# A change to a kernel

A Trainium2 kernel in raw Bass. Each change is traced through the code before it is run; then its result is given, and at the end why.

## The inputs

From the reference program:

~~~python
kernel_name = 'mk_decoder_postln_d1_seqx_r4_2cb7d6'
~~~

The reference program's inputs, by name, type and shape:

~~~text
x: float32 [2, 512, 512]
ctx_2048: float32 [2, 1024, 512]
L0_attn_wq_codes: float32 [512, 2048]
L0_attn_wq_scales: float32 [16, 2048]
L0_attn_bq: float32 [2048]
L0_attn_wk_codes: float32 [512, 2048]
L0_attn_wk_scales: float32 [16, 2048]
L0_attn_bk: float32 [2048]
L0_attn_wv_codes: float32 [512, 2048]
L0_attn_wv_scales: float32 [16, 2048]
L0_attn_bv: float32 [2048]
L0_attn_wo_codes: float32 [2048, 512]
L0_attn_wo_scales: float32 [64, 512]
L0_attn_bo: float32 [512]
L0_xattn_W_qkv: float32 [1536, 512]
L0_xattn_W_o: float32 [512, 512]
L0_xattn_beta_q: float32 []
L0_xattn_beta_k: float32 []
L0_xattn_gate: float32 []
L0_xattn_log_tau: float32 []
L0_ffn_w_gate_up: float32 [4096, 512]
L0_ffn_w_down: float32 [512, 2048]
~~~

## The kernel

This version passes the check below. Parts that the changes do not touch are left out, as marked.

~~~python
from contextlib import ExitStack
import concourse.bass as bass
from concourse import mybir
F32 = mybir.dt.float32
F32R = mybir.dt.float32r
BF16 = mybir.dt.bfloat16
ALU = mybir.AluOpType
ACT = mybir.ActivationFunctionType
AX = mybir.AxisListType.X
NB, S, D = 2, 512, 512
NH, HD = 16, 128
SC = float(HD) ** -0.5
NK = 1024
TOPK = 54
NM = 16
EPS = 1e-5
class Queue:
    def __init__(self, sem):
        self.sem = sem
        self.items = []
        self.n = 0
    def add(self, fn, waits, inc):
        if inc:
            self.n += 1
        self.items.append((waits, fn, inc))
        return (self.sem, self.n)
    def emit(self, eng):
        reached = {}
        for waits, fn, inc in self.items:
            for sem, v in waits:
                if reached.get(id(sem), 0) < v:
                    reached[id(sem)] = v
                    eng.wait_ge(sem, v)
            if fn is None:
                continue
            ins = fn(eng)
            if inc:
                ins.then_inc(self.sem, 1)
def flat(ws):
    out = []
    for w in ws:
        if w is None:
            continue
        if isinstance(w, list):
            out += flat(w)
        else:
            out.append(w)
    return out
def decoder_layer(nc, xT, xn, wq, sq, wk, sk, wv, sv, wo, so, bqk, bv, bo,
                  xwq, xwo, ctxT, ctxn, scal, wg, wu, wd, out):
    with ExitStack() as top:
        def sem(name):
            return top.enter_context(nc.semaphore(name))
        pe, act, dve, pool = (Queue(sem(n)) for n in ("s_pe", "s_act", "s_dve", "s_pool"))
        sp = Queue(None)
        def op(q, fn, *waits):
            return q.add(fn, flat(waits), True)
        class Slot:
            def __init__(self, name):
                self.sem = sem(name)
                self.n = 0
            def load(self, dst, src, *waits):
                self.n += 1
                s = self.sem
                sp.add(lambda e: e.dma_start(dst, src).then_inc(s, 16), flat(waits), False)
                return (s, 16 * self.n)
        def mm(outp, pairs, *waits, start=True, stop=True):
            ws = flat(waits)
            k = len(pairs)
            for i, (a, b) in enumerate(pairs):
                st, sp_ = start and i == 0, stop and i == k - 1
                last = i == k - 1
                def f(e, a=a, b=b, st=st, sp_=sp_):
                    return e.matmul(outp, a, b, start=st, stop=sp_)
                tok = pe.add(f, ws if i == 0 else [], last)
            return tok
        def three(ah, al, bh, bl):
            return [(al, bh), (ah, bh), (ah, bl)]
        P = [top.enter_context(nc.psum_tensor(f"p{i}", [128, 512], F32)) for i in range(8)]
        def sbt(ctx, name, shape, dt=F32):
            return ctx.enter_context(nc.sbuf_tensor(name, shape, dt))
        acc = sbt(top, "acc", [128, 8, 512])
        ident = sbt(top, "ident", [128, 128])
        bqk_t = sbt(top, "bqk_t", [128, 32])
        bv_t = sbt(top, "bv_t", [128, 16])
        nms = sbt(top, "nms", [128, 4])
        rs = sbt(top, "rs", [128, 4])
        ri = sbt(top, "ri", [128, 4])
        eps_t = sbt(top, "eps_t", [128, 1])
        sc_t = sbt(top, "sc_t", [128, 4])
        cf = sbt(top, "cf", [128, 8])
        st6 = sbt(top, "st6", [128, 8, 6])
        mv = sbt(top, "mv", [128, 8, 2])
        sd = sbt(top, "sd", [128, 8])
        rstd = sbt(top, "rstd", [128, 8])
        m8 = sbt(top, "m8", [128, 2, 8])
# ... lines 97 to 100 left out
        t_id = op(pool, lambda e: e.affine_select(
            out=ident[:, :], in_=ident[:, :], compare_op=ALU.not_equal, fill=1.0, base=0,
            pattern=[[-1, 128]], channel_multiplier=1), t_id0)
        t_eps = op(pool, lambda e: e.memset(eps_t[:, :], EPS))
        R1 = sbt(top, "R1", [128, 3 * 4096], F32R)
        WV = sbt(top, "WV", [128, 2, 4, 512], F32R)
        V = sbt(top, "V", [128, 2, 2, 4, 512], F32R)
        XT = R1[:, 0:8192].rearrange("p (b x k c) -> p b x k c", b=2, x=2, k=4)
        WQK = R1[:, 8192:12288].rearrange("p (s w x k c) -> p s w x k c", s=2, w=2, x=2, k=4)
        ph1 = ExitStack()
        WO = sbt(ph1, "WO", [128, 2, 2, 2, 512], F32R)
        QK = sbt(ph1, "QK", [128, 2, 2, 2, 512], F32R)
        OT = sbt(ph1, "OT", [128, 4, 2, 512], F32R)
        PT = sbt(ph1, "PT", [128, 2, 4, 512], F32R)
        PR = sbt(ph1, "PR", [128, 3, 512])
        RAW = sbt(ph1, "RAW", [128, 4, 512])
        SCL = sbt(ph1, "SCL", [128, 4, 512])
        JK = sbt(ph1, "JK", [128, 2, 512], BF16)
        raw_s = [Slot(f"s_raw{i}") for i in range(4)]
        scl_s = [Slot(f"s_scl{i}") for i in range(4)]
        misc_s = Slot("s_misc")
        acc_s = Slot("s_acc")
        t_b = misc_s.load(bqk_t[:, :], bqk)
        t_b = misc_s.load(bv_t[:, :], bv)
        t_b = misc_s.load(sc_t[:, :], scal)
        T_BIAS = t_b
        raw_free = [None] * 4
        npiece = [0]
        W = {}
        pend = []
        def piece_a(key, hi, lo, src, ssrc, sview, free, em, el):
            n = npiece[0]
            npiece[0] += 1
# ... lines 134 to 148 left out
            pend.append(b)
        def flush():
            while pend:
                pend.pop(0)()
        def prep_qk(j, w, em=None, el=None):
            h, s = j % 16, j % 2
            src, ss = ((wq, sq), (wk, sk))[w]
            hi = WQK[:, s, w, 0].rearrange("p a c -> p (a c)")
            lo = WQK[:, s, w, 1].rearrange("p a c -> p (a c)")
            piece_a(("qk", j, w), hi, lo, src[h], bc8(ss, h), 128, T.get(("proj", j - 2, w)),
                    em or pool, el or pool)
        def bc8(ss, h):
            return ss[:, h * 128:(h + 1) * 128].unsqueeze(1).to_broadcast((16, 8, 128))
        def prep_v(G, kt, em=None, el=None):
            g = G % 4
            ssrc = sv[:, g * 512:(g + 1) * 512].unsqueeze(1).to_broadcast((16, 8, 512))
            piece_a(("v", G), WV[:, 0, kt], WV[:, 1, kt], wv[g, kt], ssrc, 512,
                    T.get(("vproj", G - 1)), em or pool, el or dve)
# ... lines 167 to 171 left out
        T = {}
        bank = [None] * 8
        nf = [0]
        def fbank():
            k = nf[0] % 3
            nf[0] += 1
            return k, P[5 + k][:, :]
        evac = []
        def proj_qk(j, w):
            b, s = j // 16, j % 2
            k, ps = fbank()
            pairs = []
            for kt in range(4):
                pairs += three(WQK[:, s, w, 0, kt], WQK[:, s, w, 1, kt], XT[:, b, 0, kt], XT[:, b, 1, kt])
            t = mm(ps, pairs, W[("qk", j, w)], T[("xt", b)], bank[5 + k])
            T[("proj", j, w)] = t
            bias = bqk_t[:, w * 16 + j % 16:w * 16 + j % 16 + 1]
            hi, lo = QK[:, s, w, 0], QK[:, s, w, 1]
            free = T.get(("S", 4 * (j - 2) + 3))
            th = op(act, lambda e: e.activation(hi, ps, ACT.Identity, bias=bias), t, free, T_BIAS)
            def lo_():
                tl = op(dve, lambda e: e.scalar_tensor_tensor(
                    out=lo, in0=ps, scalar=bias, in1=hi, op0=ALU.add, op1=ALU.subtract), th, free, T_BIAS)
                bank[5 + k] = [th, tl]
                T[("qk", j, w)] = [th, tl]
            evac.append(lo_)
        def proj_v(G, tt):
            b = G // 4
            k, ps = fbank()
            pairs = []
            for kt in range(4):
                c = slice(tt * 128, (tt + 1) * 128)
                pairs += three(XT[:, b, 0, kt, c], XT[:, b, 1, kt, c], WV[:, 0, kt], WV[:, 1, kt])
            t = mm(ps, pairs, W[("v", G)], T[("xt", b)], bank[5 + k])
            if tt == 3:
                T[("vproj", G)] = t
            hi, lo = V[:, G % 2, 0, tt], V[:, G % 2, 1, tt]
            free = T.get(("AV", 4 * (G - 1) - 1))
            th = op(act, lambda e: e.activation(hi, ps, ACT.Copy), t, free)
            def lo_():
                tl = op(dve, lambda e: e.tensor_tensor(lo, ps, hi, ALU.subtract), th, free)
                bank[5 + k] = [th, tl]
                T.setdefault(("v", G), []).extend([th, tl])
            evac.append(lo_)
        def proj_o(p, tt):
            k, ps = fbank()
            pairs = []
# ... lines 219 to 228 left out
                ta = op(dve, lambda e: e.tensor_tensor(a, ps, a, ALU.add), t, T[("acc", r)])
# ... lines 230 to 232 left out
        def scores(i):
            j, qt = divmod(i, 4)
            s = j % 2
            c = slice(qt * 128, (qt + 1) * 128)
            ps = P[i % 2][:, :]
            T[("S", i)] = mm(ps, three(QK[:, s, 0, 0, c], QK[:, s, 0, 1, c], QK[:, s, 1, 0], QK[:, s, 1, 1]),
                             T[("qk", j, 0)], T[("qk", j, 1)], T.get(("exp", i - 2)))
            m = nms[:, i % 4:i % 4 + 1]
            tm = op(dve, lambda e: e.tensor_scalar(JK[:, i % 2, :], ps, -SC, None, ALU.mult, ALU.min, accum_out=m),
                    T[("S", i)], T.get(("max", i - 2)), T.get(("exp", i - 4)))
            T[("max", i)] = tm
        def softexp(i):
            ps = P[i % 2][:, :]
            m = nms[:, i % 4:i % 4 + 1]
            T[("exp", i)] = op(act, lambda e: e.activation(
                PR[:, i % 3, :], ps, ACT.Exp, bias=m, scale=SC, accum_out=rs[:, i % 4:i % 4 + 1]),
                T[("max", i)], T.get(("T", i - 3)), T.get(("rec", i - 4)), T_PR if i < 4 else None)
        def recip(i):
            T[("rec", i)] = op(dve, lambda e: e.reciprocal(ri[:, i % 4:i % 4 + 1], rs[:, i % 4:i % 4 + 1]),
                               T[("exp", i)], T.get(("norm", i - 4)))
        def norm(i):
            p = PR[:, i % 3, :]
            T[("norm", i)] = op(dve, lambda e: e.tensor_scalar(p, p, ri[:, i % 4:i % 4 + 1], None, ALU.mult),
                                T[("rec", i)])
        def transp(i):
            j, qt = divmod(i, 4)
            tp = P[2 + i % 2][:, :]
            free = T.get(("Tev", i - 2))
            for kt in range(4):
                c = slice(kt * 128, (kt + 1) * 128)
                t = pe.add(lambda e, c=c: e.transpose(tp[:, c], PR[:, i % 3, c], ident[:, :]),
                           flat([T[("norm", i)], free, t_id]) if kt == 0 else [], kt == 3)
            T[("T", i)] = t
            c = slice(qt * 128, (qt + 1) * 128)
            tv = tp.rearrange("p (a c) -> p a c", a=4)
            hi, lo = PT[:, 0, :, c], PT[:, 1, :, c]
            fr = T.get(("AV", j - 1))
            th = op(act, lambda e: e.activation(hi, tv, ACT.Copy), t, fr)
            def lo_():
                tl = op(dve, lambda e: e.tensor_tensor(lo, tv, hi, ALU.subtract), th, fr)
                T[("Tev", i)] = [th, tl]
            evac.append(lo_)
        def av(j):
            G, hh = j // 4, j % 4
            c = slice(hh * 128, (hh + 1) * 128)
            pairs = []
            for kt in range(4):
                pairs += three(V[:, G % 2, 0, kt, c], V[:, G % 2, 1, kt, c], PT[:, 0, kt], PT[:, 1, kt])
            ps = P[4][:, :]
            t = mm(ps, pairs, T[("v", G)], [T[("Tev", 4 * j + q)] for q in range(4)], T.get(("ot", j - 1)))
            T[("AV", j)] = t
            bias = bv_t[:, j % 16:j % 16 + 1]
            hi, lo = OT[:, j % 4, 0], OT[:, j % 4, 1]
            fr = T.get(("woproj", j // 2 - 2))
            th = op(act, lambda e: e.activation(hi, ps, ACT.Identity, bias=bias), t, fr, T_BIAS)
            def lo_():
                tl = op(dve, lambda e: e.scalar_tensor_tensor(
                    out=lo, in0=ps, scalar=bias, in1=hi, op0=ALU.add, op1=ALU.subtract), th, fr, T_BIAS)
                T[("ot", j)] = [th, tl]
            evac.append(lo_)
        def evacs():
            while evac:
                evac.pop(0)()
        def load_x(b):
            for kt in range(4):
                n = npiece[0]
                npiece[0] += 1
                k = n % 4
                td = raw_s[k].load(RAW[:, k, :], xT[b][:, kt * 512:(kt + 1) * 512], raw_free[k])
                raw, hi, lo = RAW[:, k, :], XT[:, b, 0, kt], XT[:, b, 1, kt]
                th = op(act, lambda e, raw=raw, hi=hi: e.activation(hi, raw, ACT.Copy), td)
                tl = op(dve, lambda e, raw=raw, hi=hi, lo=lo: e.tensor_tensor(lo, raw, hi, ALU.subtract), th)
                raw_free[k] = tl
                T.setdefault(("xt", b), []).extend([th, tl])
        def ln(r):
            a = acc[:, r]
            t1 = op(dve, lambda e: e.bn_stats(st6[:, r, :], a), T[("acc", r)])
            t2 = op(dve, lambda e: e.bn_aggr(mv[:, r, :], st6[:, r, :]), t1)
            return t2
        def ln_sqrt(b, ts):
            v = mv[:, 4 * b:4 * b + 4, 1]
            t = op(act, lambda e: e.activation(sd[:, 4 * b:4 * b + 4], v, ACT.Sqrt, bias=eps_t[:, 0:1]), ts, t_eps)
            return op(dve, lambda e: e.reciprocal(rstd[:, 4 * b:4 * b + 4], sd[:, 4 * b:4 * b + 4]), t)
        def ln_apply(r, t):
            a = acc[:, r]
            T[("acc", r)] = op(dve, lambda e: e.tensor_scalar(
                a, a, mv[:, r, 0:1], rstd[:, r:r + 1], ALU.subtract, ALU.mult), t)
        def to_T(r, dst, k, free):
            tp = P[k][:, :]
            for kt in range(4):
                c = slice(kt * 128, (kt + 1) * 128)
                t = pe.add(lambda e, c=c: e.transpose(tp[:, c], acc[:, r, c], ident[:, :]),
                           flat([T[("acc", r)], bank[k], t_id]) if kt == 0 else [], kt == 3)
            c = slice((r % 4) * 128, (r % 4 + 1) * 128)
            tv = tp.rearrange("p (a c) -> p a c", a=4)
            hi, lo = dst[:, 0, :, c], dst[:, 1, :, c]
            th = op(act, lambda e: e.activation(hi, tv, ACT.Copy), t, free)
            tl = op(dve, lambda e: e.tensor_tensor(lo, tv, hi, ALU.subtract), th, free)
            bank[k] = [th, tl]
            return [th, tl]
        def layer_norm(b):
            ts = [ln(4 * b + i) for i in range(4)]
            t = ln_sqrt(b, ts)
            for i in range(4):
                ln_apply(4 * b + i, t)
        def layer_norm_each(r):
            t = ln(r)
            v = mv[:, r, 1:2]
            t = op(act, lambda e: e.activation(sd[:, r:r + 1], v, ACT.Sqrt, bias=eps_t[:, 0:1]), t, t_eps)
            t = op(dve, lambda e: e.reciprocal(rstd[:, r:r + 1], sd[:, r:r + 1]), t)
            ln_apply(r, t)
        def piece_s(key, hi, lo, src, free, el=pool):
            n = npiece[0]
            npiece[0] += 1
            k = n % 4
            td = raw_s[k].load(RAW[:, k, :], src, raw_free[k])
            raw = RAW[:, k, :]
            th = op(act, lambda e: e.activation(hi, raw, ACT.Copy), td, free)
            def b():
                tl = op(el, lambda e: e.tensor_tensor(lo, raw, hi, ALU.subtract), th, free)
                raw_free[k] = tl
                T.setdefault(key, []).extend([th, tl])
            pend.append(b)
        XW = WV
        QX = V
        X2T = R1[:, 0:4096].rearrange("p (x k c) -> p x k c", x=2, k=4)
        CT = R1[:, 4096:12288].rearrange("p (k x c) -> p k x c", k=4, x=2)
        def q_proj_tile(b, m, k):
            ps = P[k][:, :]
            c = slice(m * 128, (m + 1) * 128)
            pairs = []
            for kt in range(4):
                pairs += three(XW[:, 0, kt, c], XW[:, 1, kt, c], X2T[:, 0, kt], X2T[:, 1, kt])
            t = mm(ps, pairs, T[("xw",)], T[("x2t", b)], bank[k])
            hi, lo = QX[:, b, 0, m], QX[:, b, 1, m]
            fr = T[("AV", 27 + 4 * b)]
            th = op(act, lambda e: e.activation(hi, ps, ACT.Copy), t, fr)
            tl = op(dve, lambda e: e.tensor_tensor(lo, ps, hi, ALU.subtract), th, fr)
            bank[k] = [th, tl]
            T.setdefault(("qx", b), []).extend([th, tl])
            T[("qlast", b)] = t
        NJ = 32
        load_x(0)
        prep_qk(0, 0, dve, dve)
        prep_qk(0, 1, pool, dve)
        flush()
        for kt in range(4):
            prep_v(0, kt, dve if kt % 2 else pool, dve)
            flush()
        t_acc = acc_s.load(acc[:, :, :], xn)
        t_bo = misc_s.load(PR[:, 2, :], bo.to_broadcast((128, 512)))
        for r in range(8):
            T[("acc", r)] = op(pool, lambda e, r=r: e.tensor_tensor(acc[:, r], acc[:, r], PR[:, 2, :], ALU.add),
                               t_acc, t_bo)
        T_PR = T[("acc", 7)]
        proj_qk(0, 0)
        proj_qk(0, 1)
        evacs()
        for tt in range(4):
            proj_v(0, tt)
            evacs()
        prep_qk(1, 0)
# ... lines 395 to 405 left out
        t2 = op(act, lambda e: e.activation(cf[:, 1:2], lt, ACT.Exp))
# ... lines 407 to 409 left out
        tb = op(dve, lambda e: e.tensor_scalar(cf[:, 5:6], cf[:, 3:4], bq_, None, ALU.mult), t)
        t = op(dve, lambda e: e.scalar_tensor_tensor(out=cf[:, 6:7], in0=cf[:, 4:5], scalar=bk_,
                                                     in1=cf[:, 5:6], op0=ALU.mult, op1=ALU.add), ta, tb)
        T_CF = op(dve, lambda e: e.tensor_scalar(cf[:, 7:8], cf[:, 6:7], cf[:, 1:2], float(D) ** -0.5,
                                                 ALU.mult, ALU.mult), t, t2)
        nct = [0]
        for i in range(4 * NJ):
# ... lines 417 to 420 left out
                proj_qk(j + 1, qt)
            if i + 1 < 4 * NJ:
                norm(i + 1)
            if qt == 0 and j > 0:
                av(j - 1)
            if qt >= 2 and j >= 2:
                proj_o(j // 2 - 1, 2 * (j % 2) + qt - 2)
# ... lines 428 to 430 left out
                    proj_v(g1, j % 4 - 1)
                if (j % 4, qt) == (3, 3):
                    proj_v(g1, 3)
            transp(i)
            if i + 2 < 4 * NJ:
                scores(i + 2)
            evacs()
# ... lines 438 to 448 left out
            for f in todo:
                f()
                while len(pend) > 1:
                    pend.pop(0)()
            if j == 10 and qt == 3:
                flush()
                load_x(1)
            if j == 18:
                if qt == 0:
                    t_ln = [ln(r) for r in range(4)]
                elif qt == 1:
                    t_ln = ln_sqrt(0, t_ln)
                else:
                    ln_apply(2 * qt - 4, t_ln)
                    ln_apply(2 * qt - 3, t_ln)
            if j == 19:
                k, _ = fbank()
                T.setdefault(("x2t", 0), []).extend(to_T(qt, X2T, 5 + k, None))
            if j == 29:
                piece_s(("xw",), XW[:, 0, qt], XW[:, 1, qt], xwq[:, qt], T[("vproj", 7)])
            if j == 31:
                k, _ = fbank()
                q_proj_tile(0, qt, 5 + k)
            if j >= 30 and j * 4 + qt >= 122:
                for u in range(2) if qt >= 2 or j == 31 else ():
                    n = nct[0]
                    if n < 8:
                        nct[0] += 1
                        kt, c = n // 2, slice((n % 2) * 512, (n % 2 + 1) * 512)
                        piece_s(("ct", 0), CT[:, kt, 0, c], CT[:, kt, 1, c], ctxT[0][:, kt, c],
                                T[("proj", 31, 1)])
                        while len(pend) > 1:
                            pend.pop(0)()
        flush()
        av(NJ - 1)
        evacs()
        for tt in range(4):
            proj_o(NJ // 2 - 1, tt)
            evacs()
        ph1.close()
        ends = [(q.sem, q.n) for q in (pe, act, dve, pool)]
        for q in (pe, act, dve, pool, sp):
            q.add(None, ends, False)
        ph2 = ExitStack()
        WF = sbt(ph2, "WF", [128, 4, 2, 512], F32R)
        CN = sbt(ph2, "CN", [128, 2, 2, 512], F32R)
        PX = sbt(ph2, "PX", [128, 2, 8, 512], F32R)
        SX = sbt(ph2, "SX", [128, 4, 1024])
        WX = sbt(ph2, "WX", [128, 2, 1024])
        RW = sbt(ph2, "RW", [128, 4, 512])
        SG = sbt(ph2, "SG", [128, 2, 512])
        OX = X2T
        WD = R1[:, 4096:7168].rearrange("p (s x c) -> p s x c", s=3, x=2)
        X3T = V[:, 0]
        HH = R1[:, 7168:9216].rearrange("p (s x c) -> p s x c", s=2, x=2)
# ... lines 504 to 506 left out
        nr = [0]
        def split(hi, lo, src, free, el=pool):
            k = nr[0] % 4
            nr[0] += 1
            td = rw_s[k].load(RW[:, k, :], src, rw_free[k])
            raw = RW[:, k, :]
            th = op(act, lambda e: e.activation(hi, raw, ACT.Copy), td, free)
            tl = op(el, lambda e: e.tensor_tensor(lo, raw, hi, ALU.subtract), th, free)
            rw_free[k] = tl
            return [th, tl]
        def load_ct(b, free):
            r = []
            for kt in range(4):
                for hf in range(2):
                    c = slice(hf * 512, (hf + 1) * 512)
                    r += split(CT[:, kt, 0, c], CT[:, kt, 1, c], ctxT[b][:, kt, c], free)
            T[("ct", b)] = r
        def xscores(b, qt):
            n = 4 * b + qt
            sl = n % 4
            tk = []
            for hf in range(2):
                k = 2 * (n % 2) + hf
                ps = P[k][:, :]
                c, cc = slice(qt * 128, (qt + 1) * 128), slice(hf * 512, (hf + 1) * 512)
                pairs = []
                for m in range(4):
                    pairs += three(QX[:, b, 0, m, c], QX[:, b, 1, m, c], CT[:, m, 0, cc], CT[:, m, 1, cc])
                t = mm(ps, pairs, T[("qx", b)], T[("ct", b)], bank[k])
                T[("sx", b)] = t
                o = SX[:, sl, cc]
                t = op(act, lambda e, o=o, ps=ps: e.activation(o, ps, ACT.Copy, scale=cf[:, 7:8]), t, T_CF,
                       T.get(("mask", n - 4)))
                bank[k] = t
                tk.append(t)
            T[("s", n)] = tk
        def topk(n):
            s = SX[:, n % 4, :]
            wk_ = WX[:, n % 2, :]
            src, t = s, T[("s", n)]
            tmr = tn = None
            m = m8[:, n % 2, :]
            for r in range(7):
                t = op(dve, lambda e, src=src: e.max(m, src), t, tmr, tn, T.get(("mask", n - 2)))
                if r == 0:
                    tn = op(dve, lambda e: e.tensor_scalar(nmx[:, n:n + 1], m[:, 0:1], -1.0, None, ALU.mult), t)
                yield
                if r < 6:
                    tmr = op(dve, lambda e, src=src: e.match_replace(wk_, m, src, -3.0e38), t,
                             T.get(("TX", n - 2)))
                    src = wk_
                    yield
            te = op(act, lambda e: e.activation(wk_, s, ACT.Exp, bias=nmx[:, n:n + 1]), t, tn)
            yield
            thr = m8[:, n % 2, 5:6]
            tk = op(dve, lambda e: e.scalar_tensor_tensor(out=wk_, in0=s, scalar=thr, in1=wk_, op0=ALU.is_ge,
                                                          op1=ALU.mult, accum_out=rsx[:, n:n + 1]), te)
            T[("mask", n)] = tk
            yield
            t = op(dve, lambda e: e.reciprocal(rix[:, n:n + 1], rsx[:, n:n + 1]), tk)
            T[("px", n)] = op(dve, lambda e: e.tensor_scalar(wk_, wk_, rix[:, n:n + 1], None, ALU.mult), t)
            yield
        def transx(n, ks):
            qt = n % 4
            c = slice(qt * 128, (qt + 1) * 128)
            for hf in range(2):
                k = ks[hf % len(ks)]
                tp = P[k][:, :]
                for a in range(4):
                    cs = slice(hf * 512 + a * 128, hf * 512 + (a + 1) * 128)
                    cd = slice(a * 128, (a + 1) * 128)
                    t = pe.add(lambda e, cs=cs, cd=cd, tp=tp: e.transpose(tp[:, cd], WX[:, n % 2, cs], ident[:, :]),
                               flat([T[("px", n)], bank[k]]) if a == 0 else [], a == 3)
                tv = tp.rearrange("p (a c) -> p a c", a=4)
                hi, lo = PX[:, 0, 4 * hf:4 * hf + 4, c], PX[:, 1, 4 * hf:4 * hf + 4, c]
                fr = T.get(("avx", n // 4 - 1))
                th = op(act, lambda e, hi=hi, tv=tv: e.activation(hi, tv, ACT.Copy), t, fr)
                tl = op(dve, lambda e, hi=hi, lo=lo, tv=tv: e.tensor_tensor(lo, tv, hi, ALU.subtract), th, fr)
                bank[k] = [th, tl]
                T.setdefault(("ptx", n // 4), []).extend([th, tl])
            T[("TX", n)] = t
        cn_free = [None] * 2
        def load_cn(b, kt):
            k = kt % 2
            T[("cn", b, kt)] = split(CN[:, k, 0], CN[:, k, 1], ctxn[b, kt], cn_free[k])
        def avx(b, w_o):
            for kt in range(8):
                for m in range(4):
                    c = slice(m * 128, (m + 1) * 128)
                    t = mm(P[m][:, :], three(CN[:, kt % 2, 0, c], CN[:, kt % 2, 1, c], PX[:, 0, kt], PX[:, 1, kt]),
                           T[("cn", b, kt)], T[("ptx", b)], bank[m] if kt == 0 else None,
                           start=kt == 0, stop=kt == 7)
                    if kt == 7:
                        T[("avm", m)] = t
                cn_free[kt % 2] = t
                if kt + 2 < 8:
                    load_cn(b, kt + 2)
            T[("avx", b)] = t
            ot = []
            for m in range(4):
                hi, lo, ps = OX[:, 0, m], OX[:, 1, m], P[m][:, :]
                fr = T.get(("ox_free",))
                th = op(act, lambda e, hi=hi, ps=ps: e.activation(hi, ps, ACT.Copy), T[("avm", m)], fr)
                tl = op(dve, lambda e, hi=hi, lo=lo, ps=ps: e.tensor_tensor(lo, ps, hi, ALU.subtract), th, fr)
                bank[m] = [th, tl]
                ot += [th, tl]
            for tt in range(4):
                r = 4 * b + tt
                k = 4 + tt % 4
                ps = P[k][:, :]
                c = slice(tt * 128, (tt + 1) * 128)
                pairs = []
                for m in range(4):
                    pairs += three(OX[:, 0, m, c], OX[:, 1, m, c], XW[:, 0, m], XW[:, 1, m])
                t = mm(ps, pairs, w_o, ot, bank[k])
                a = acc[:, r]
                ta = op(dve, lambda e, a=a, ps=ps: e.tensor_tensor(a, ps, a, ALU.add), t, T[("acc", r)])
                bank[k] = ta
                T[("acc", r)] = ta
            T[("ox_free",)] = t
        gu_free = [None] * 2
        wd_free = [None] * 3
        def load_gu(n):
            m, s = n % NM, n % 2
            T[("gu", n)] = [split(WF[:, 2 * s + i, 0], WF[:, 2 * s + i, 1], src, gu_free[s])
                            for i, src in enumerate((wg[m], wu[m]))]
        def load_wd(n):
            T[("wd", n)] = split(WD[:, n % 3, 0], WD[:, n % 3, 1], wd[n % NM], [wd_free[n % 3], T[("sx", 1)]])
        def ffn(b, weave):
            x3 = T[("x3", b)]
            def gu(n):
                m, s = n % NM, n % 2
                tg = []
                for i in range(2):
                    k = 4 + (2 * n + i) % 3
                    ps = P[k][:, :]
                    pairs = []
                    for kt in range(4):
                        c = slice(kt * 128, (kt + 1) * 128)
                        pairs += three(WF[:, 2 * s + i, 0, c], WF[:, 2 * s + i, 1, c], X3T[:, 0, kt], X3T[:, 1, kt])
                    tg.append((mm(ps, pairs, T[("gu", n)][i], x3, bank[k]), ps, k))
                (t0, g, kg), (t1, u, ku) = tg
                T[("x3_free",)] = gu_free[s] = t1
                hf = SG[:, s, :]
                ts = op(act, lambda e: e.activation(hf, g, ACT.Silu), t0, T.get(("hl", n - 2)))
                bank[kg] = ts
                th = op(dve, lambda e: e.tensor_tensor(hf, u, hf, ALU.mult), t1, ts)
                bank[ku] = th
                T[("hf", n)] = th
                fr = T.get(("down", n - 2))
                hi, lo = HH[:, s, 0, :], HH[:, s, 1, :]
                a = op(act, lambda e: e.activation(hi, hf, ACT.Copy), th, fr, T[("sx", 1)])
                c = op(dve, lambda e: e.tensor_tensor(lo, hf, hi, ALU.subtract), a, fr)
                T[("hl", n)] = [a, c]
            def down(n):
                m, s = n % NM, n % 2
                for tt in range(4):
                    c = slice(tt * 128, (tt + 1) * 128)
                    t = mm(P[tt][:, :], three(HH[:, s, 0, c], HH[:, s, 1, c], WD[:, n % 3, 0], WD[:, n % 3, 1]),
                           T[("hl", n)], T[("wd", n)], bank[tt] if m == 0 else None,
                           start=m == 0, stop=m == NM - 1)
                    if m == NM - 1:
                        T[("dn", tt)] = t
                T[("down", n)] = t
                wd_free[n % 3] = t
            for m in range(NM + 1):
                n = NM * b + m
                if m < NM:
                    gu(n)
                if m < NM and n + 2 < 2 * NM:
                    load_gu(n + 2)
                weave(m)
                if m > 0:
                    down(n - 1)
                    if n + 2 < 2 * NM:
                        load_wd(n + 2)
            for tt in range(4):
                r = 4 * b + tt
                a, ps = acc[:, r], P[tt][:, :]
                ta = op(dve, lambda e, a=a, ps=ps: e.tensor_tensor(a, ps, a, ALU.add), T[("dn", tt)], T[("acc", r)])
                bank[tt] = ta
                T[("acc", r)] = ta
        tb = [4, 5]
        def topk_all():
            g = [topk(n) for n in range(8)]
            for _ in range(13):
                next(g[0])
                yield
            for n in range(8):
                next(g[n])
                nx = g[n + 1] if n < 7 else None
                for _ in range(2):
                    if nx:
                        next(nx)
                        yield
                next(g[n])
                if nx:
                    next(nx)
                    yield
                next(g[n])
                transx(n, list(tb))
                yield
                if nx:
                    for _ in range(10):
                        next(nx)
                        yield
        gen = topk_all()
        def run(k):
            for _ in range(k):
                next(gen, None)
        xscores(0, 0)
        layer_norm(1)
        load_cn(0, 0)
        load_cn(0, 1)
        xscores(0, 1)
        run(2)
        T[("x2t", 1)] = []
        for i in range(4):
            T[("x2t", 1)] += to_T(4 + i, X2T, 6 + i % 2, T[("qlast", 0)])
            run(1)
        for m in range(4):
            q_proj_tile(1, m, 6 + m % 2)
            run(2)
        T[("ox_free",)] = T[("qlast", 1)]
        w_o = []
        for kt in range(4):
            w_o += split(XW[:, 0, kt], XW[:, 1, kt], xwo[:, kt], T[("qlast", 1)])
        xscores(0, 2)
        xscores(0, 3)
        load_ct(1, T[("sx", 0)])
        run(5)
        xscores(1, 0)
        run(16)
        xscores(1, 1)
        run(16)
        load_gu(0)
        load_gu(1)
        xscores(1, 2)
        while ("px", 3) not in T:
            run(1)
        avx(0, w_o)
        xscores(1, 3)
        load_wd(0)
        load_wd(1)
        load_wd(2)
        load_cn(1, 0)
        load_cn(1, 1)
        def x3(b):
            T[("x3", b)] = []
            for i in range(4):
                layer_norm_each(4 * b + i)
            for i in range(4):
                T[("x3", b)] += to_T(4 * b + i, X3T, 6 + i % 2, [T.get(("x3_free",)), T[("sx", 0)]])
        x3(0)
        tb[:] = [7]
        def weave(m):
            run(4)
        ffn(0, weave)
        run(1000)
        avx(1, w_o)
        x3(1)
        for i in range(4):
            layer_norm_each(i)
            out_s.load(out[i], acc[:, i], T[("acc", i)])
        ffn(1, lambda m: None)
        for i in range(4, 8):
            layer_norm_each(i)
# ... lines 774 to 778 left out
        def _(e):
            sp.emit(e)
        @block.tensor
        def _(e):
            pe.emit(e)
        @block.vector
        def _(e):
            dve.emit(e)
        @block.scalar
        def _(e):
            act.emit(e)
        @block.gpsimd
        def _(e):
            pool.emit(e)
def kernel(**inputs):
# ... lines 794 to 797 left out
    a = {k: np.asarray(v) for k, v in inputs.items()}
    def qk(w):
        return w.reshape(16, 4, 8, 16, 128).transpose(3, 0, 2, 1, 4).reshape(16, 128, 512)
    def rows(w):
        return w.reshape(4, 128, -1).transpose(1, 0, 2)
    x, ctx = a["x"], a["ctx_2048"]
    gu = a["L0_ffn_w_gate_up"]
    def inner(w):
        return w.reshape(16, 128, 4, 128).transpose(0, 3, 2, 1).reshape(16, 128, 512)
# ... lines 807 to 826 left out
    for name, v in arrays.items():
        v = np.ascontiguousarray(v)
        sent["in_" + name] = v
        args[name] = nc.dram_tensor("in_" + name, v.shape, mb.dt.from_np(v.dtype), kind="ExternalInput").ap()
    args["out"] = nc.dram_tensor("out_x", (8, 128, 512), mb.dt.float32, kind="ExternalOutput").ap()
# ... lines 832 to 835 left out
~~~

## The check

Each version is built for the chip and then run in the instruction-level simulator with its race detector on. The run must end, and the outputs must be finite and agree with the reference within bounds. A version can fail by a data race, a semaphore race, a deadlock, NaN or inf, wrong values, a read of memory that it has not written, or a refusal by the build. The simulator fills memory that was never written with NaN and refuses most reads of bytes that still belong to an earlier tile.

## Change 1, to the kernel above

~~~diff
--- before.py
+++ after.py
@@ -64,7 +64,7 @@
                 s = self.sem
                 sp.add(lambda e: e.dma_start(dst, src).then_inc(s, 16), flat(waits), False)
                 return (s, 16 * self.n)
-        def mm(outp, pairs, *waits, start=True, stop=True):
+        def mm(outp, pairs, *waits, start=True, stop=True, at={}):
             ws = flat(waits)
             k = len(pairs)
             for i, (a, b) in enumerate(pairs):
@@ -72,7 +72,7 @@
                 last = i == k - 1
                 def f(e, a=a, b=b, st=st, sp_=sp_):
                     return e.matmul(outp, a, b, start=st, stop=sp_)
-                tok = pe.add(f, ws if i == 0 else [], last)
+                tok = pe.add(f, (ws if i == 0 else []) + flat(at.get(i, [])), last)
             return tok
         def three(ah, al, bh, bl):
             return [(al, bh), (ah, bh), (ah, bl)]
@@ -86,6 +86,7 @@
         nms = sbt(top, "nms", [128, 4])
         rs = sbt(top, "rs", [128, 4])
         ri = sbt(top, "ri", [128, 4])
+        dm = sbt(top, "dm", [128, 1])
         eps_t = sbt(top, "eps_t", [128, 1])
         sc_t = sbt(top, "sc_t", [128, 4])
         cf = sbt(top, "cf", [128, 8])
@@ -115,6 +116,7 @@
         PR = sbt(ph1, "PR", [128, 3, 512])
         RAW = sbt(ph1, "RAW", [128, 4, 512])
         SCL = sbt(ph1, "SCL", [128, 4, 512])
+        BO = sbt(ph1, "BO", [128, 512])
         JK = sbt(ph1, "JK", [128, 2, 512], BF16)
         raw_s = [Slot(f"s_raw{i}") for i in range(4)]
         scl_s = [Slot(f"s_scl{i}") for i in range(4)]
@@ -183,7 +185,8 @@
             pairs = []
             for kt in range(4):
                 pairs += three(WQK[:, s, w, 0, kt], WQK[:, s, w, 1, kt], XT[:, b, 0, kt], XT[:, b, 1, kt])
-            t = mm(ps, pairs, W[("qk", j, w)], T[("xt", b)], bank[5 + k])
+            xt = T[("xt", b)]
+            t = mm(ps, pairs, W[("qk", j, w)], bank[5 + k], at={3 * a: xt[2 * a:2 * a + 2] for a in range(4)})
             T[("proj", j, w)] = t
             bias = bqk_t[:, w * 16 + j % 16:w * 16 + j % 16 + 1]
             hi, lo = QK[:, s, w, 0], QK[:, s, w, 1]
@@ -202,7 +205,8 @@
             for kt in range(4):
                 c = slice(tt * 128, (tt + 1) * 128)
                 pairs += three(XT[:, b, 0, kt, c], XT[:, b, 1, kt, c], WV[:, 0, kt], WV[:, 1, kt])
-            t = mm(ps, pairs, W[("v", G)], T[("xt", b)], bank[5 + k])
+            wv_ = W[("v", G)]
+            t = mm(ps, pairs, T[("xt", b)], bank[5 + k], at={3 * a: wv_[2 * a:2 * a + 2] for a in range(4)})
             if tt == 3:
                 T[("vproj", G)] = t
             hi, lo = V[:, G % 2, 0, tt], V[:, G % 2, 1, tt]
@@ -246,7 +250,7 @@
             m = nms[:, i % 4:i % 4 + 1]
             T[("exp", i)] = op(act, lambda e: e.activation(
                 PR[:, i % 3, :], ps, ACT.Exp, bias=m, scale=SC, accum_out=rs[:, i % 4:i % 4 + 1]),
-                T[("max", i)], T.get(("T", i - 3)), T.get(("rec", i - 4)), T_PR if i < 4 else None)
+                T[("max", i)], T.get(("T", i - 3)), T.get(("rec", i - 4)))
         def recip(i):
             T[("rec", i)] = op(dve, lambda e: e.reciprocal(ri[:, i % 4:i % 4 + 1], rs[:, i % 4:i % 4 + 1]),
                                T[("exp", i)], T.get(("norm", i - 4)))
@@ -307,8 +311,15 @@
         def ln(r):
             a = acc[:, r]
             t1 = op(dve, lambda e: e.bn_stats(st6[:, r, :], a), T[("acc", r)])
-            t2 = op(dve, lambda e: e.bn_aggr(mv[:, r, :], st6[:, r, :]), t1)
-            return t2
+            return op(dve, lambda e: e.bn_aggr(mv[:, r, :], st6[:, r, :]), t1)
+        def ln_stats(r, st):
+            last = st.pop("last", None)
+            if r is not None:
+                a = acc[:, r]
+                st["last"] = (r, op(dve, lambda e: e.bn_stats(st6[:, r, :], a), T[("acc", r)]))
+            if last:
+                q, tq = last
+                st.setdefault("t", []).append(op(dve, lambda e: e.bn_aggr(mv[:, q, :], st6[:, q, :]), tq))
         def ln_sqrt(b, ts):
             v = mv[:, 4 * b:4 * b + 4, 1]
             t = op(act, lambda e: e.activation(sd[:, 4 * b:4 * b + 4], v, ACT.Sqrt, bias=eps_t[:, 0:1]), ts, t_eps)
@@ -317,24 +328,33 @@
             a = acc[:, r]
             T[("acc", r)] = op(dve, lambda e: e.tensor_scalar(
                 a, a, mv[:, r, 0:1], rstd[:, r:r + 1], ALU.subtract, ALU.mult), t)
-        def to_T(r, dst, k, free):
+        late = {}
+        def bank_free(k):
+            if k in late:
+                late[k]()
+            return bank[k]
+        def deferred(k, f):
+            def g():
+                if late.get(k) is g:
+                    del late[k]
+                    f()
+            late[k] = g
+            return g
+        def to_T(r, dst, k, free, into):
             tp = P[k][:, :]
             for kt in range(4):
                 c = slice(kt * 128, (kt + 1) * 128)
                 t = pe.add(lambda e, c=c: e.transpose(tp[:, c], acc[:, r, c], ident[:, :]),
-                           flat([T[("acc", r)], bank[k], t_id]) if kt == 0 else [], kt == 3)
+                           flat([T[("acc", r)], bank_free(k), t_id]) if kt == 0 else [], kt == 3)
             c = slice((r % 4) * 128, (r % 4 + 1) * 128)
             tv = tp.rearrange("p (a c) -> p a c", a=4)
             hi, lo = dst[:, 0, :, c], dst[:, 1, :, c]
             th = op(act, lambda e: e.activation(hi, tv, ACT.Copy), t, free)
-            tl = op(dve, lambda e: e.tensor_tensor(lo, tv, hi, ALU.subtract), th, free)
-            bank[k] = [th, tl]
-            return [th, tl]
-        def layer_norm(b):
-            ts = [ln(4 * b + i) for i in range(4)]
-            t = ln_sqrt(b, ts)
-            for i in range(4):
-                ln_apply(4 * b + i, t)
+            def lo_():
+                tl = op(dve, lambda e: e.tensor_tensor(lo, tv, hi, ALU.subtract), th, free)
+                bank[k] = [th, tl]
+                into.extend([th, tl])
+            return deferred(k, lo_)
         def layer_norm_each(r):
             t = ln(r)
             v = mv[:, r, 1:2]
@@ -363,7 +383,7 @@
             pairs = []
             for kt in range(4):
                 pairs += three(XW[:, 0, kt, c], XW[:, 1, kt, c], X2T[:, 0, kt], X2T[:, 1, kt])
-            t = mm(ps, pairs, T[("xw",)], T[("x2t", b)], bank[k])
+            t = mm(ps, pairs, T[("xw",)], T[("x2t", b)], bank_free(k))
             hi, lo = QX[:, b, 0, m], QX[:, b, 1, m]
             fr = T[("AV", 27 + 4 * b)]
             th = op(act, lambda e: e.activation(hi, ps, ACT.Copy), t, fr)
@@ -372,19 +392,18 @@
             T.setdefault(("qx", b), []).extend([th, tl])
             T[("qlast", b)] = t
         NJ = 32
+        prep_qk(0, 0, pool, dve)
+        flush()
         load_x(0)
-        prep_qk(0, 0, dve, dve)
         prep_qk(0, 1, pool, dve)
         flush()
         for kt in range(4):
             prep_v(0, kt, dve if kt % 2 else pool, dve)
             flush()
         t_acc = acc_s.load(acc[:, :, :], xn)
-        t_bo = misc_s.load(PR[:, 2, :], bo.to_broadcast((128, 512)))
-        for r in range(8):
-            T[("acc", r)] = op(pool, lambda e, r=r: e.tensor_tensor(acc[:, r], acc[:, r], PR[:, 2, :], ALU.add),
-                               t_acc, t_bo)
-        T_PR = T[("acc", 7)]
+        t_bo = misc_s.load(BO[:, :], bo.to_broadcast((128, 512)))
+        def add_bo(r):
+            T[("acc", r)] = op(pool, lambda e: e.tensor_tensor(acc[:, r], acc[:, r], BO[:, :], ALU.add), t_acc, t_bo)
         proj_qk(0, 0)
         proj_qk(0, 1)
         evacs()
@@ -421,6 +440,8 @@
                 proj_qk(j + 1, qt)
             if i + 1 < 4 * NJ:
                 norm(i + 1)
+            if qt == 3:
+                transp(i)
             if qt == 0 and j > 0:
                 av(j - 1)
             if qt >= 2 and j >= 2:
@@ -431,7 +452,8 @@
                     proj_v(g1, j % 4 - 1)
                 if (j % 4, qt) == (3, 3):
                     proj_v(g1, 3)
-            transp(i)
+            if qt < 3:
+                transp(i)
             if i + 2 < 4 * NJ:
                 scores(i + 2)
             evacs()
@@ -453,6 +475,8 @@
             if j == 10 and qt == 3:
                 flush()
                 load_x(1)
+            if j in (1, 5):
+                add_bo(j - 1 + qt)
             if j == 18:
                 if qt == 0:
                     t_ln = [ln(r) for r in range(4)]
@@ -463,7 +487,7 @@
                     ln_apply(2 * qt - 3, t_ln)
             if j == 19:
                 k, _ = fbank()
-                T.setdefault(("x2t", 0), []).extend(to_T(qt, X2T, 5 + k, None))
+                to_T(qt, X2T, 5 + k, None, T.setdefault(("x2t", 0), []))()
             if j == 29:
                 piece_s(("xw",), XW[:, 0, qt], XW[:, 1, qt], xwq[:, qt], T[("vproj", 7)])
             if j == 31:
@@ -482,9 +506,12 @@
         flush()
         av(NJ - 1)
         evacs()
+        st = {}
         for tt in range(4):
             proj_o(NJ // 2 - 1, tt)
             evacs()
+            ln_stats(4 + tt, st)
+        ln_stats(None, st)
         ph1.close()
         ends = [(q.sem, q.n) for q in (pe, act, dve, pool)]
         for q in (pe, act, dve, pool, sp):
@@ -523,6 +550,9 @@
             T[("ct", b)] = r
         def xscores(b, qt):
             n = 4 * b + qt
+            if ("s", n) in T:
+                return
+            assert n < 4 or ("mask", n - 4) in T
             sl = n % 4
             tk = []
             for hf in range(2):
@@ -532,7 +562,7 @@
                 pairs = []
                 for m in range(4):
                     pairs += three(QX[:, b, 0, m, c], QX[:, b, 1, m, c], CT[:, m, 0, cc], CT[:, m, 1, cc])
-                t = mm(ps, pairs, T[("qx", b)], T[("ct", b)], bank[k])
+                t = mm(ps, pairs, T[("qx", b)], T[("ct", b)], bank_free(k))
                 T[("sx", b)] = t
                 o = SX[:, sl, cc]
                 t = op(act, lambda e, o=o, ps=ps: e.activation(o, ps, ACT.Copy, scale=cf[:, 7:8]), t, T_CF,
@@ -566,35 +596,35 @@
             t = op(dve, lambda e: e.reciprocal(rix[:, n:n + 1], rsx[:, n:n + 1]), tk)
             T[("px", n)] = op(dve, lambda e: e.tensor_scalar(wk_, wk_, rix[:, n:n + 1], None, ALU.mult), t)
             yield
-        def transx(n, ks):
+        def transx(n, hf, k):
             qt = n % 4
             c = slice(qt * 128, (qt + 1) * 128)
-            for hf in range(2):
-                k = ks[hf % len(ks)]
-                tp = P[k][:, :]
-                for a in range(4):
-                    cs = slice(hf * 512 + a * 128, hf * 512 + (a + 1) * 128)
-                    cd = slice(a * 128, (a + 1) * 128)
-                    t = pe.add(lambda e, cs=cs, cd=cd, tp=tp: e.transpose(tp[:, cd], WX[:, n % 2, cs], ident[:, :]),
-                               flat([T[("px", n)], bank[k]]) if a == 0 else [], a == 3)
-                tv = tp.rearrange("p (a c) -> p a c", a=4)
-                hi, lo = PX[:, 0, 4 * hf:4 * hf + 4, c], PX[:, 1, 4 * hf:4 * hf + 4, c]
-                fr = T.get(("avx", n // 4 - 1))
-                th = op(act, lambda e, hi=hi, tv=tv: e.activation(hi, tv, ACT.Copy), t, fr)
-                tl = op(dve, lambda e, hi=hi, lo=lo, tv=tv: e.tensor_tensor(lo, tv, hi, ALU.subtract), th, fr)
+            tp = P[k][:, :]
+            for a in range(4):
+                cs = slice(hf * 512 + a * 128, hf * 512 + (a + 1) * 128)
+                cd = slice(a * 128, (a + 1) * 128)
+                t = pe.add(lambda e, cs=cs, cd=cd: e.transpose(tp[:, cd], WX[:, n % 2, cs], ident[:, :]),
+                           flat([T[("px", n)], bank_free(k)]) if a == 0 else [], a == 3)
+            tv = tp.rearrange("p (a c) -> p a c", a=4)
+            hi, lo = PX[:, 0, 4 * hf:4 * hf + 4, c], PX[:, 1, 4 * hf:4 * hf + 4, c]
+            fr = T.get(("avx", n // 4 - 1))
+            th = op(act, lambda e: e.activation(hi, tv, ACT.Copy), t, fr)
+            T[("TX", n)] = t
+            def lo_():
+                tl = op(dve, lambda e: e.tensor_tensor(lo, tv, hi, ALU.subtract), th, fr)
                 bank[k] = [th, tl]
                 T.setdefault(("ptx", n // 4), []).extend([th, tl])
-            T[("TX", n)] = t
+            return deferred(k, lo_)
         cn_free = [None] * 2
         def load_cn(b, kt):
             k = kt % 2
             T[("cn", b, kt)] = split(CN[:, k, 0], CN[:, k, 1], ctxn[b, kt], cn_free[k])
-        def avx(b, w_o):
+        def avx(b, w_o, between):
             for kt in range(8):
                 for m in range(4):
                     c = slice(m * 128, (m + 1) * 128)
                     t = mm(P[m][:, :], three(CN[:, kt % 2, 0, c], CN[:, kt % 2, 1, c], PX[:, 0, kt], PX[:, 1, kt]),
-                           T[("cn", b, kt)], T[("ptx", b)], bank[m] if kt == 0 else None,
+                           T[("cn", b, kt)], T[("ptx", b)], bank_free(m) if kt == 0 else None,
                            start=kt == 0, stop=kt == 7)
                     if kt == 7:
                         T[("avm", m)] = t
@@ -610,6 +640,10 @@
                 tl = op(dve, lambda e, hi=hi, lo=lo, ps=ps: e.tensor_tensor(lo, ps, hi, ALU.subtract), th, fr)
                 bank[m] = [th, tl]
                 ot += [th, tl]
+            op(act, lambda e: e.activation(dm[:, 0:1], eps_t[:, 0:1], ACT.Sqrt), t_eps, T.get(("dm",)))
+            T[("dm",)] = (act.sem, act.n)
+            between()
+            st = {}
             for tt in range(4):
                 r = 4 * b + tt
                 k = 4 + tt % 4
@@ -618,12 +652,26 @@
                 pairs = []
                 for m in range(4):
                     pairs += three(OX[:, 0, m, c], OX[:, 1, m, c], XW[:, 0, m], XW[:, 1, m])
-                t = mm(ps, pairs, w_o, ot, bank[k])
+                t = mm(ps, pairs, w_o, ot, bank_free(k))
                 a = acc[:, r]
                 ta = op(dve, lambda e, a=a, ps=ps: e.tensor_tensor(a, ps, a, ALU.add), t, T[("acc", r)])
                 bank[k] = ta
                 T[("acc", r)] = ta
+                ln_stats(r, st)
             T[("ox_free",)] = t
+            ln_stats(None, st)
+            tn = ln_sqrt(b, st["t"])
+            T[("x3", b)] = []
+            los = []
+            for i in range(4):
+                ln_apply(4 * b + i, tn)
+                los.append(to_T(4 * b + i, X3T, 4 + i, [T.get(("x3_free",)), T[("sx", 0)]], T[("x3", b)]))
+                if i == 2:
+                    los.pop(0)()
+            for f in los:
+                f()
+            op(act, lambda e: e.activation(dm[:, 0:1], eps_t[:, 0:1], ACT.Silu), t_eps, T[("dm",)])
+            T[("dm",)] = (act.sem, act.n)
         gu_free = [None] * 2
         wd_free = [None] * 3
         def load_gu(n):
@@ -644,7 +692,7 @@
                     for kt in range(4):
                         c = slice(kt * 128, (kt + 1) * 128)
                         pairs += three(WF[:, 2 * s + i, 0, c], WF[:, 2 * s + i, 1, c], X3T[:, 0, kt], X3T[:, 1, kt])
-                    tg.append((mm(ps, pairs, T[("gu", n)][i], x3, bank[k]), ps, k))
+                    tg.append((mm(ps, pairs, T[("gu", n)][i], x3, bank_free(k)), ps, k))
                 (t0, g, kg), (t1, u, ku) = tg
                 T[("x3_free",)] = gu_free[s] = t1
                 hf = SG[:, s, :]
@@ -663,7 +711,7 @@
                 for tt in range(4):
                     c = slice(tt * 128, (tt + 1) * 128)
                     t = mm(P[tt][:, :], three(HH[:, s, 0, c], HH[:, s, 1, c], WD[:, n % 3, 0], WD[:, n % 3, 1]),
-                           T[("hl", n)], T[("wd", n)], bank[tt] if m == 0 else None,
+                           T[("hl", n)], T[("wd", n)], bank_free(tt) if m == 0 else None,
                            start=m == 0, stop=m == NM - 1)
                     if m == NM - 1:
                         T[("dn", tt)] = t
@@ -687,43 +735,54 @@
                 bank[tt] = ta
                 T[("acc", r)] = ta
         tb = [4, 5]
+        def stream(first):
+            for n in range(first, 8, 2):
+                if ("s", n) not in T:
+                    xscores(n // 4, n % 4)
+                yield from topk(n)
+                lo0 = transx(n, 0, tb[0])
+                yield
+                if len(tb) > 1:
+                    lo1 = transx(n, 1, tb[1])
+                    lo0()
+                else:
+                    lo0()
+                    yield
+                    yield
+                    lo1 = transx(n, 1, tb[0])
+                yield
+                lo1()
         def topk_all():
-            g = [topk(n) for n in range(8)]
-            for _ in range(13):
-                next(g[0])
+            ab = [stream(0), stream(1)]
+            for _ in range(3):
+                next(ab[0])
                 yield
-            for n in range(8):
-                next(g[n])
-                nx = g[n + 1] if n < 7 else None
-                for _ in range(2):
-                    if nx:
-                        next(nx)
+            while ab:
+                for g in list(ab)[::-1]:
+                    try:
+                        next(g)
                         yield
-                next(g[n])
-                if nx:
-                    next(nx)
-                    yield
-                next(g[n])
-                transx(n, list(tb))
-                yield
-                if nx:
-                    for _ in range(10):
-                        next(nx)
-                        yield
+                    except StopIteration:
+                        ab.remove(g)
         gen = topk_all()
         def run(k):
             for _ in range(k):
                 next(gen, None)
+        def until(*key):
+            while key not in T:
+                next(gen)
         xscores(0, 0)
-        layer_norm(1)
+        tn = ln_sqrt(1, st["t"])
+        for r in range(4, 8):
+            ln_apply(r, tn)
         load_cn(0, 0)
         load_cn(0, 1)
+        T[("x2t", 1)] = []
+        los = [to_T(4 + i, X2T, 4 + i, T[("qlast", 0)], T[("x2t", 1)]) for i in range(4)]
+        for f in los:
+            f()
         xscores(0, 1)
-        run(2)
-        T[("x2t", 1)] = []
-        for i in range(4):
-            T[("x2t", 1)] += to_T(4 + i, X2T, 6 + i % 2, T[("qlast", 0)])
-            run(1)
+        run(5)
         for m in range(4):
             q_proj_tile(1, m, 6 + m % 2)
             run(2)
@@ -734,37 +793,26 @@
         xscores(0, 2)
         xscores(0, 3)
         load_ct(1, T[("sx", 0)])
-        run(5)
+        until("mask", 0)
         xscores(1, 0)
-        run(16)
+        until("mask", 1)
         xscores(1, 1)
-        run(16)
         load_gu(0)
         load_gu(1)
+        until("mask", 2)
         xscores(1, 2)
-        while ("px", 3) not in T:
+        while len(T.get(("ptx", 0), [])) < 16:
             run(1)
-        avx(0, w_o)
-        xscores(1, 3)
+        avx(0, w_o, lambda: xscores(1, 3))
         load_wd(0)
         load_wd(1)
         load_wd(2)
         load_cn(1, 0)
         load_cn(1, 1)
-        def x3(b):
-            T[("x3", b)] = []
-            for i in range(4):
-                layer_norm_each(4 * b + i)
-            for i in range(4):
-                T[("x3", b)] += to_T(4 * b + i, X3T, 6 + i % 2, [T.get(("x3_free",)), T[("sx", 0)]])
-        x3(0)
         tb[:] = [7]
-        def weave(m):
-            run(4)
-        ffn(0, weave)
+        ffn(0, lambda m: run(4))
         run(1000)
-        avx(1, w_o)
-        x3(1)
+        avx(1, w_o, lambda: None)
         for i in range(4):
             layer_norm_each(i)
             out_s.load(out[i], acc[:, i], T[("acc", i)])
~~~

### Trace

1. The diff, hunk by hunk.
- `mm` gains `at`, which adds waits at a given pair index.
- New tensors are `dm` [128,1] in `top` and `BO` [128,512] in `ph1`.
- `proj_qk` spreads the XT waits and `proj_v` spreads the WV waits, both at indices 0, 3, 6, 9.
- `softexp` loses `T_PR`; bo goes to `BO`, and `add_bo` moves into the loop at j = 1 and 5.
- `ln_stats`, `late`, `bank_free` and `deferred` are new. `to_T` and `transx` return a deferred lo half.
- The prologue runs `prep_qk(0,0)` before `load_x(0)`, on pool.
- `transp(i)` moves ahead of `proj_o`/`proj_v` when qt = 3.
- `avx` absorbs the norm and X3T transposes on banks 4..7 and adds writes to `dm`.
- Two `stream` generators replace the single top-k pipeline, with new `run`/`until` counts.

2. Space. The large `top` tensors are acc 16384, R1 49152, WV 16384 and V 32768, giving 114688. The small ones, with ident, nmx, rsx and rix (the last three taken as 8 floats each, their lines being left out), add about 1288. ph1 is WO, QK, OT and PT 65536, PR 6144, RAW 8192, SCL 8192, BO 2048, JK 2048, giving 92160. ph2 is WF 16384, CN 8192, PX 32768, SX 16384, WX 8192, RW 8192, SG 4096, giving 94208. The phases peak at 208136 and 210184 bytes. The Trainium skill's SBUF page gives about 208 KiB usable, 212992 bytes. `BO` does not even set the peak, and `dm` adds 4 bytes before padding.

3. Can a cycle form? Each `op`, `pe.add` or load waits only on tokens that an earlier Python call returned. `at` takes slices of existing lists too. The global trace order is therefore a topological order, and no cycle over the four queues and sp exists.

4. Are the spread waits aligned with the reads? `load_x` does `extend([th, tl])` per kt, so `xt[2*a:2*a+2]` is piece a, and `three` gives three pairs per kt. Pair 3a is the first to touch XT kt = a. `flat` unpacks the slice. For `W[("v", G)]` the extending line in `piece_a` is left out; its twin `piece_s` appends [th, tl] per piece, in kt order. Two entries per piece would align; this part rests on an unseen line.

5. Prologue slots. n = 0 is `prep_qk(0,0)`, flushed, which should set its release. `load_x` takes n = 1..4, and n = 4 reuses slot 0, so it must wait on that piece. `prep_qk(0,1)` is n = 5, slot 1, and `raw_free[1] = tl` comes from `load_x`. The intervening flush puts the release before the reuse. The body of `piece_a` is left out.

6. Bias add. `misc_s` still carries three loads and then bo: T_BIAS is 48 and `t_bo` is 64. Could the bo load's increments satisfy the wait for 48? The bo load still comes tenth-piece-late on sp with no wait of its own, so its position relative to T_BIAS is not altered by moving its destination. PR[:,2] is no longer written by DMA or read by pool, so the lost `T_PR` protected nothing now. `add_bo(j - 1 + qt)` covers rows 0..3 at j = 1 and 4..7 at j = 5. The first `proj_o` runs at j = 2, and batch 1 rows at j = 18 (p = 8). Its visible `T[("acc", r)]` wait therefore meets the add. `BO` is loaded before and read only through `t_bo`.

7. `transp` at qt = 3, for example i = 7. `T[("norm", 7)]` was made by `norm(i + 1)` in trip 6; `fr` is AV(j-1), added at qt = 0; the bank waits on Tev(5). Its lo enters `evac` ahead of the projections' lo halves and is emptied by the same `evacs()`, before `av(j)` reads Tev. Nothing is lost.

8. Deferred halves. Can a bank be reused before its lo read? `g` runs only if `late.get(k) is g`, and `bank_free` runs it and then returns the new `bank[k]`. Deferred banks are 4..7. `to_T`, `q_proj_tile`, `xscores`, `transx`, `avx` and `gu` all use `bank_free`; the phase 1 call at j = 19 is invoked at once with `()`. The lo waits on `th`, so ScalarE and VectorE never overlap on that bank, which the Trainium skill's PSUM page demands.

9. Phase 2 start. The four `to_T` calls use banks 4..7 and all `los` run before `q_proj_tile(1, ...)` reads `T[("x2t", 1)]`. `st["t"]` holds four bn_aggr tokens, since `ln_stats(None, st)` closes row 7. The later `st` in `avx` is local.

10. Stream counts. `topk` yields 7 + 6 + 3 = 16 times and each n adds two yields for transx, 18 in all. Before the explicit scores only 5 + 8 = 13 steps run, so no stream leaves n = 0 or 1. Then `until("mask", 0)` precedes n = 4, `until("mask", 1)` n = 5, `until("mask", 2)` n = 6; each satisfies the assert and the SX wait `T.get(("mask", n - 4))`. Full qx(1) and ct(1) exist by then.

11. Could `transx(4, ...)` run before `avx(0)`, where `T.get(("avx", 0))` is still None and PX would be overwritten? The loop stops when `ptx` 0 holds 16 entries: four n, two halves, two tokens each. The last is stream 1's `lo1()` for n = 3, at its 37th resume. Stream 0 leads by about three, so it stands near its 39th resume, only a few steps into `topk(4)`. Its transx comes about 13 steps later. At that same resume stream 1 enters n = 5, whose scores already exist. PX is safe.

12. WX and m8 by parity belong to one stream. `topk(n + 2)` starts after the second `transx(n)`, so `T.get(("TX", n - 2))` is the hf = 1 token. The change `tb[:] = [7]` comes with both streams inside `topk`, and `len(tb) > 1` is re-evaluated later. Two streams sharing bank 7 go through `bank_free(7)`.

13. `avx(0)`: banks 0..3 are evacuated before `between()` issues xscores(1,3) on 2 and 3, with mask(3) present. `load_wd` follows, so its `T[("sx", 1)]` wait covers the last CT read. The X3T write waits for `T[("sx", 0)]` and `x3_free`; all four los finish before `ffn` takes `T[("x3", b)]`.

14. Norm reuse. bn_stats waits for `T[("acc", r)]`, which descends from ln_apply, rstd and sqrt, so st6, mv, sd and rstd readers are finished. `dm` is written after `t_eps` and the previous `dm` token; its input `eps_t` is initialised. Silu and Sqrt of 1e-5 are finite.

15. Weighing. No certain fault is found. The riskiest new access is the PX write by `transx(4, ...)`, closed by `while len(T.get(("ptx", 0), [])) < 16` with an 18-step stream. The residual risk lies in the left-out `piece_a` token list. The forecast is a pass.

Verdict before the run: it passes the check (chance of passing: 84 in 100).

### Result

The version passed the check.

## Why change 1 passed

A near version failed with a data race:

~~~text
PsumBankConflict: PSUM bank conflict (core 0): PE WRITE(p7) and the earlier Activation READ(p7) both use PSUM bank 7, partitions 0-31, and nothing orders them: the earlier instruction is Activation instruction #662 and engine PE is only synchronized with Activation instructions through #659.
Prior Instruction I-9838 : ACT Activation wait:S[s_pe]>=570 out=[dt.float32r@PX_set+128:[[8192, 128], [512, 4], [1, 128]]] in=[dt.float32@p7_set:[[512, 128], [1, 512]], 0, 1, 0] func=ActivationFunctionType.Copy  update:S[s_act]++1
[cut]
~~~

From that version to this one (the hunks that bear on the fault; 8 others are left out):

~~~diff
--- before.py
+++ after.py
@@ -329,4 +329,16 @@
             T[("acc", r)] = op(dve, lambda e: e.tensor_scalar(
                 a, a, mv[:, r, 0:1], rstd[:, r:r + 1], ALU.subtract, ALU.mult), t)
+        late = {}
+        def bank_free(k):
+            if k in late:
+                late[k]()
+            return bank[k]
+        def deferred(k, f):
+            def g():
+                if late.get(k) is g:
+                    del late[k]
+                    f()
+            late[k] = g
+            return g
         def to_T(r, dst, k, free, into):
             tp = P[k][:, :]
@@ -593,5 +605,5 @@
                 cd = slice(a * 128, (a + 1) * 128)
                 t = pe.add(lambda e, cs=cs, cd=cd: e.transpose(tp[:, cd], WX[:, n % 2, cs], ident[:, :]),
-                           flat([T[("px", n)], bank[k]]) if a == 0 else [], a == 3)
+                           flat([T[("px", n)], bank_free(k)]) if a == 0 else [], a == 3)
             tv = tp.rearrange("p (a c) -> p a c", a=4)
             hi, lo = PX[:, 0, 4 * hf:4 * hf + 4, c], PX[:, 1, 4 * hf:4 * hf + 4, c]
@@ -603,5 +615,5 @@
                 bank[k] = [th, tl]
                 T.setdefault(("ptx", n // 4), []).extend([th, tl])
-            return lo_
+            return deferred(k, lo_)
         cn_free = [None] * 2
         def load_cn(b, kt):
~~~

The riskiest place is bank 7 once `tb[:] = [7]` is set. `transx` now registers `bank[k] = [th, tl]` only inside the deferred `lo_`, and both streams transpose into that bank.

Stream 0 leads by three resumes. With one bank, each n issues half 0, and half 1 follows three resumes later. So stream 1's `transx(5, 0, 7)` and stream 0's `transx(4, 1, 7)` fall in the same round, before stream 1 resumes to call `lo0()`.

Here `bank_free(7)` finds stream 1's closure in `late`, runs it, and returns the fresh `[th, tl]`. PE then waits for both readers. The later `lo0()` does nothing, because `late.get(k) is g` fails.

The near version returned plain `lo_` and read `bank[k]`, still an older token. Its message shows PE writing p7 while synchronized with Activation only through #659, whereas the reading copy is #662. That copy writes `PX_set+128`, which is qt = 1, half 0, so n = 5. The PE instruction is likely the half 1 transpose of n = 4; the message does not name it.

The rule comes from the message and from the Trainium skill's PSUM page: two engines on one bank and quadrant must be ordered.

On a chip. No chip run of this version is shown, and a pass in the simulator leaves that open.

The trace in hindsight. The forecast was right. Steps 8 and 12 decided it: they name `bank_free` and bank 7, but never place the two streams' halves in the same round, which is where the token would be stale.

Step 10 is false in "each n adds two yields for transx, 18 in all": with `tb` at [7] the else branch gives four yields, 20 in all. The figure holds for n = 0 to 3, where steps 11 and 15 use it.

Step 11's "about 13 steps" counts to 14 (resume 39 to 53), harmless.

The byte sums of step 2 recount correctly, with nmx, rsx and rix assumed. Steps 4 and 5 rest on the left-out `piece_a` body, and the result settles both for the checker. Step 6's question about the wait for 48 was closed weakly; the pass settles it for the checker only.

To carry over. When a change defers the operation that records a PSUM bank's release token, and interleaved generators share that bank, step the generators to the resume where one reuses the bank before the other's deferred call, and check that the reuse forces that call first.
